# A change to a kernel

A Trainium2 kernel in raw Bass. Each change is traced through the code before it is run; then its result is given, and at the end why.

## The inputs

From the reference program:

~~~python
kernel_name = 'mk_seq_postln_d1_jaxref_r4_b1f5cf'
_drawn_inputs = setup_inputs
def setup_inputs(seed: int=0):
    np.random.seed(seed)
    _w = jnp.asarray
    def _L0_attn_setup():
        import jax, jax.numpy as jnp
        import numpy as np
        B, SQ, HIDDEN = (2, 512, 512)
        HEADS, GROUPS, KVC = (16, 4, 128)
        HPG = HEADS // GROUPS
        LAYER_INDEX = 1
        SCALE = KVC ** (-0.5)
        key = jax.random.key(seed)
        k1, k2, k3, k4 = jax.random.split(key, 4)
        return {'x': jax.random.normal(k1, (B, SQ, HIDDEN), jnp.float32), 'w_q': jax.random.normal(k2, (HIDDEN, HEADS * KVC), jnp.float32) * 0.02, 'w_kv': jax.random.normal(k3, (HIDDEN, 2 * GROUPS * KVC), jnp.float32) * 0.02, 'w_dense': jax.random.normal(k4, (HEADS * KVC, HIDDEN), jnp.float32) * 0.02}
    _L0_attn_in = _L0_attn_setup()
    def _L0_ffn_setup():
        import jax, jax.numpy as jnp
        import numpy as np
        D_MODEL = 512
        D_EXPERT = 2048
        EPS = 1e-08
        def ternary_quant(w):
            scale = jnp.mean(jnp.abs(w)) + EPS
            q = jnp.clip(jnp.round(w / scale), -1.0, 1.0) * scale
            return w + jax.lax.stop_gradient(q - w)
        key = jax.random.key(seed)
        k_x, k_up, k_gate, k_down = jax.random.split(key, 4)
        std_in = 1.0 / np.sqrt(D_MODEL)
        std_exp = 1.0 / np.sqrt(D_EXPERT)
        return {'x': jax.random.normal(k_x, (4, 512, D_MODEL), dtype=jnp.float32), 'W_up': jax.random.normal(k_up, (D_EXPERT, D_MODEL), dtype=jnp.float32) * std_in, 'W_gate': jax.random.normal(k_gate, (D_EXPERT, D_MODEL), dtype=jnp.float32) * std_in, 'W_down': jax.random.normal(k_down, (D_MODEL, D_EXPERT), dtype=jnp.float32) * std_exp}
    _L0_ffn_in = _L0_ffn_setup()
    _d = {'L0_attn_x': _L0_attn_in['x'], 'L0_attn_w_q': _L0_attn_in['w_q'], 'L0_attn_w_kv': _L0_attn_in['w_kv'], 'L0_attn_w_dense': _L0_attn_in['w_dense'], 'L0_ffn_W_up': _L0_ffn_in['W_up'], 'L0_ffn_W_gate': _L0_ffn_in['W_gate'], 'L0_ffn_W_down': _L0_ffn_in['W_down']}
    _x0 = _d['L0_attn_x']
    _d['L0_attn_x'] = jax.random.normal(jax.random.fold_in(jax.random.key(seed), 1), (4, 512, 512), dtype=_x0.dtype)
    del _x0
    return _d
def setup_inputs(seed=0):
    import zlib
    import numpy as np
    out = dict(_drawn_inputs(seed))
    spreads = {}
    factors = {'L0_attn_w_q': 6.013}
    for name, (base, spread) in spreads.items():
        noise = np.random.default_rng([zlib.crc32(name.encode()), seed]).standard_normal(out[name].shape)
        drawn = base * np.exp(spread * noise) if base else spread * noise
        out[name] = jnp.asarray(drawn.astype(out[name].dtype))
    for name, factor in factors.items():
        out[name] = (out[name] * factor).astype(out[name].dtype)
    return out
~~~

## The kernel

This version passes the check below. Parts that the changes do not touch are left out, as marked.

~~~python
from contextlib import ExitStack
import concourse.bass as bass
from concourse import mybir
F32 = mybir.dt.float32
F32R = mybir.dt.float32r
ALU = mybir.AluOpType
ACT = mybir.ActivationFunctionType
P = 128
B = 4
S = 512
D = 512
KT = D // P
G = 4
HPG = 4
# ... lines 15 to 19 left out
N = B * HPG
# ... lines 21 to 36 left out
def layer(nc, x, x_t, w_q, w_k, w_v, w_dense, w_up, w_gate, w_down, out):
    with ExitStack() as ctx:
# ... lines 39 to 48 left out
        wa_hi = sb("wa_hi", [P, HPG, KT * P], F32R)
        wa_lo = sb("wa_lo", [P, HPG, KT * P], F32R)
        with nc.sbuf_tensor("t_12", [P, 2 * HPG, D], F32) as t_12:
            pass
        wd_hi = sb("wd_hi", [P, HPG, D], F32R)
        wd_lo = sb("wd_lo", [P, HPG, D], F32R)
        wk_hi = sb("wk_hi", [P, KT * P], F32R)
        wk_lo = sb("wk_lo", [P, KT * P], F32R)
        raw = sb("raw", [P, RAW, 512])
# ... lines 58 to 74 left out
        mid_lo = sb("mid_lo", [P, 6, S], F32R)
        mask = sb("mask", [P, S], mybir.dt.bfloat16)
        ident = sb("ident", [P, P])
        ones = sb("ones", [P, P])
        rowmax = sb("rowmax", [P, 2, QT])
        negmax = sb("negmax", [P, 2, QT])
        rowsum = sb("rowsum", [P, 2, QT])
        rinv = sb("rinv", [P, 2, QT])
        abs_part = sb("abs_part", [P, 3, N])
        abs_sum = sb("abs_sum", [P, 4])
        scales = sb("scales", [P, 4])
        thr = sb("thr", [P, 4])
        nthr = sb("nthr", [P, 4])
        stats = sb("stats", [P, QT, 6])
        mv = sb("mv", [P, QT, 2])
        std = sb("std", [P, QT])
        rstd = sb("rstd", [P, QT])
        mv_end = sb("mv_end", [P, QT, 2])
        std_end = sb("std_end", [P, QT])
        rstd_end = sb("rstd_end", [P, QT])
        power = sb("power", [P, QT])
        shift = sb("shift", [P, QT])
        ps = ctx.enter_context(nc.psum_tensor("ps", [P, 8, 512], F32))
        flat = ps[:, :, :].rearrange("p a b -> p (a b)")
        K_BANK, Q_BANK, CTX_BANK = 3, 5, 6
        TURN_BANKS = (4, 3)
        UP_BANKS, GATE_BANKS, DOWN_BANKS, X1_BANKS = (0, 1), (5, 2), (6, 7, 3, 4), (3, 4)
        TOT = flat[:, S_PSUM[2] + 3 * P:S_PSUM[2] + 3 * P + 3]
        up_w = (stage[:, 0, 0, :], wk_hi[:], wa_hi[:, 0, :], wa_hi[:, 1, :])
        gate_w = (stage[:, 0, 1, :], wk_lo[:], wa_lo[:, 0, :], wa_lo[:, 1, :])
        down_w = (wa_hi[:, 2, :], wa_lo[:, 2, :], wa_hi[:, 3, :], wa_lo[:, 3, :])
        stats_slots = {8: (0, 1), 9: (2, 3)}
        aggregate_slot = 9
        norm_slots = {10: (0, 1), 11: (2, 3)}
        end_tern = {7: (0, 1), 11: (2, 3), 15: (4, 5)}
        below_slots = {6: 0, 7: 1, 8: 2, 10: 3, 12: 4, 13: 5}
        amid = {s: [] for s in range(G * N)}
        behind = {s: [] for s in range(G * N)}
        for b, t, s, at in ((0, 1, 0, behind), (0, 2, 0, behind), (0, 3, 0, behind), (1, 0, 1, amid), (1, 1, 1, behind),
                            (1, 2, 2, amid), (1, 3, 3, amid), (2, 0, 4, amid), (2, 1, 4, behind), (2, 2, 5, behind),
                            (2, 3, 8, behind), (3, 0, 9, amid), (3, 1, 9, behind), (3, 2, 12, behind),
                            (3, 3, 13, amid)):
            at[s].append(("v", b, t))
# ... lines 118 to 128 stand in the diff
        late = {s: behind[s - 1][-1:] if s else [("v", 0, 0)] for s in range(G * N + 1)}
        in_turn = [("v", 0, 0)] + [p for s in range(G * N) for p in amid[s] + behind[s]]
        turn_of = {p: r for r, p in enumerate(in_turn)}
        N_TURNS = len(in_turn)
        def turn_bank(p):
            return ps[:, TURN_BANKS[turn_of[p] % 2], :]
        x1_tiles = [(b, k) for b in range(B) for k in range(KT)]
        def resid_of(b):
            return (resid if b < 2 else resid_late)[:, b % 2 * QT:(b % 2 + 1) * QT, :]
        N_EARLY = KT
        late_x1 = {ET: (8, 9), ET + 1: (10, 11), 2 * ET + 1: (12, 13), 2 * ET + 2: (14, 15)}
        def x1_at(m):
            b, k = x1_tiles[m]
            return k, slice(b * S, (b + 1) * S), X1_BANKS[m % 2]
        sil = probs[:, 0:1024].rearrange("p (a s) -> p a s", a=2)
        hid = [raw[:, n, :] for n in (0, 1)]
        below = [raw[:, n, :] for n in (2, 3)]
        def mid_place(b, h):
            return (b % 2) * 2 + h if h < 2 else 2 + h
        def mid_of(b, h):
            return mid_hi[:, mid_place(b, h), :], mid_lo[:, mid_place(b, h), :]
        def hidden_of(c, b, et):
            place = (b % 2) * 4 + et if c == 0 or b < 2 else (et // 2 ^ c // (C - 1)) * 4 + b % 2 * 2 + et % 2
            if place in (2, 3):
                at = slice((place - 2) * S, (place - 1) * S)
                return pt_hi[:, 0, at], pt_lo[:, 0, at]
            place -= 2 if place > 3 else 0
            return mid_hi[:, place, :], mid_lo[:, place, :]
# ... lines 157 to 215 left out
        w_hi_done = sem("w_hi_done")
# ... lines 217 to 263 left out
        below_done = sem("below_done")
# ... lines 265 to 275 left out
        t_sum = sem("t_sum")
        t_hi_done = sem("t_hi_done")
        t_split = sem("t_split")
        a_summed = sem("a_summed")
        quad_made = sem("quad_made")
        part_copied = sem("part_copied")
        partial = sem("partial")
        fourth = sem("fourth")
        quad_silu = sem("quad_silu")
        quad_hid = sem("quad_hid")
        quad_hi = sem("quad_hi")
        quad_split = sem("quad_split")
        first = [("k", 0, 0)] + [("q", 0, h) for h in range(HPG)]
        x_pieces = [("x", b, k) for b in range(B) for k in range(KT)]
        v_pieces = [("v", 0, k) for k in range(KT)]
        current = [("d", 0, h) for h in range(HPG)]
        ahead = [("k", 1, 0)] + [("q", 1, h) for h in range(HPG)]
        PER_G = len(current) + len(ahead)
        N_FIRST = len(first)
        def order_of(piece, phase, g=0):
            return first.index(piece) if phase == "first" else N_FIRST + g * PER_G + (current + ahead).index(piece)
        def raw_of(i):
            return raw[:, i % RAW, :]
        def raw_wait(engine, i):
            engine.wait_ge(raw_landed[i % RAW], 16 * (i // RAW + 1))
        on_vector = [("k", 0, 0)] + x_pieces[:KT] + [("q", 0, 0)] + v_pieces[:2]
        on_pool_x = x_pieces[KT:]
        on_pool_w = v_pieces[2:] + first[2:]
# ... lines 304 to 312 stand in the diff
            if kind == "x":
                return resid[:, b % 2 * QT + k, :]
            if kind == "v":
                return (probs if k < 2 else turned)[:, k % 2 * S:(k % 2 + 1) * S]
            return raw_of(order_of(piece, "first"))
        def first_landed(engine, piece):
            kind, b, k = piece
            if kind == "x":
                engine.wait_ge(x_landed[b][k], 16)
            elif kind == "v":
                engine.wait_ge(wv_landed[k], 16)
            else:
                raw_wait(engine, order_of(piece, "first"))
        def parts(piece):
            kind, i, j = piece
            at = slice(i * S, (i + 1) * S)
            return {"x": lambda: (xt_hi[:, j, at], xt_lo[:, j, at]),
                    "k": lambda: (wk_hi[:], wk_lo[:]), "v": lambda: (wv_hi[:, j, :], wv_lo[:, j, :]),
                    "q": lambda: (wa_hi[:, j, :], wa_lo[:, j, :]),
                    "d": lambda: (wd_hi[:, j, :], wd_lo[:, j, :])}[kind]()
        def source(piece, g):
            kind, ahead_by, j = piece
            if kind == "x":
                return x_t[ahead_by, j]
            if kind == "v":
                return w_v[:, :, j * P:(j + 1) * P].rearrange("g p c -> p g c")
            return w_k[g + ahead_by] if kind == "k" else {"q": w_q, "d": w_dense}[kind][g + ahead_by, j]
        LANDED0 = 16 * (3 * N // FRAW)
# ... lines 341 to 344 left out
        def _(sp):
# ... lines 346 to 370 left out
                    sp.wait_ge(turn_freed, START + turn_of[p] + 1)
                    sp.dma_start(v_aside[b][:, :, t, :], stage[:, (b * QT + t) % 2, :, :].bitcast(F32)).then_inc(v_sent[b][t], 16)
            def fetch_v(k, t):
                g, b = divmod(k, B)
                if g == 0:
                    sp.wait_ge(v_sent[b][t], 16)
                sp.wait_ge(ctx_ready, START + k * HPG)
                sp.dma_start(vals[:, :, t * P:(t + 1) * P].bitcast(F32),
                             v_aside[b][:, :, t, g * P:(g + 1) * P]).then_inc(v_landed, 16)
            def send(head, pairs, par):
                sp.wait_ge(turn_landed[par], 16 * TURNS * (pairs + 1))
                sp.sem_inc(sp_passed, 1)
                sp.wait_ge(turn_done, head + 1)
                sp.dma_start(aside[par], turned[:]).then_inc(turn_sent[par], 16)
            def read_back(head, pairs, par):
                sp.wait_ge(ctx_ready, START + head // 2 * 2)
                sp.sem_inc(sp_passed, 1)
                sp.wait_ge(turn_sent[par], 16 * (pairs + 1))
                for kb in range(4):
                    sp.dma_start(
                        in_quarters(pt_lo[32 * kb:32 * kb + 32, par, :], 0, PER_A).bitcast(F32),
                        aside[par].rearrange("(a s) (kb c) -> kb s a c", a=4, kb=4)[kb]).then_inc(turn_landed[par], 16)
            def load_ffn(m, at):
                w, et = order0[m]
                sp.dma_start(fraw[:, at % FRAW, :], (w_up, w_gate)[w][0, et]).then_inc(fraw_landed[at % FRAW], 16)
            order0 = [(w, et) for et in range(ET) for w in (0, 1)]
            loads = {1: (0, 1), 2: (2, 3), 6: (4,), 7: (5,), 8: (6,), 9: (7,), 11: (8,)}
            tern_loads = {8: (3, 4), 12: (5, 6)}
# ... lines 399 to 405 stand in the diff
                    i = order_of(piece, "loop", g)
                    sp.wait_ge(w_split, i - RAW + 1)
                    sp.dma_start(raw_of(i), source(piece, g)).then_inc(raw_landed[i % RAW], 16)
                for n in range(N):
                    head = g * N + n
                    for p in late[head]:
                        keep_v(p)
                    if g > G - 2:
# ... lines 414 to 425 stand in the diff
                            sp.wait_ge(x_split_pool, KT)
                            for piece in x_pieces[3 * KT:]:
                                load_first(piece)
                    for k, t in fetches.get(head, ()):
                        fetch_v(k, t)
                    for b, t in resid_loads.get(head, ()):
                        if b < 2:
                            sp.wait_ge(x_split_pool, (b + 2) * KT)
                        else:
                            sp.wait_ge(turn_ready, turn_of["v", B - 1, QT - 1] + 1)
                        sp.dma_start(resid_of(b)[:, t, :], x_nat[b][:, t, :]).then_inc(resid_loaded[b][t], 16)
                    for m in loads.get(n, ()):
                        if m < len(current):
                            load(m)
                        else:
                            if g < G - 1:
                                load(m)
                    if n == 0:
                        if g > G - 2:
                            sp.wait_ge(abs_done, 3 * N)
                            for m in range(FRAW):
                                load_ffn(m, m)
            sp.wait_ge(tern_done, 2 * ET - FRAW)
            load_ffn(2 * ET - 1, 2 * ET - 1)
            for c in range(C):
                for m in range(3 * ET):
                    at = 2 * ET + m
                    if m < ET:
# ... lines 454 to 469 left out
        def _(pool):
# ... lines 471 to 502 left out
            def pt_low(head, par):
                for half, (lo, hi) in enumerate(HALVES):
                    pool.wait_ge(pt_hi_done, START + head * 2 + half + 1)
                    to = in_quarters(pt_lo[:, par, :], lo, hi)
                    nc.gpsimd.tensor_tensor(to, to.bitcast(F32), in_quarters(pt_hi[:, par, :], lo, hi).bitcast(F32),
                                            ALU.subtract).then_inc(pt_split, 1)
            def one_over_std(at, tiles, before, mv, std, rstd):
                pool.wait_ge(stats_done, tiles)
                nc.gpsimd.tensor_scalar(std[:, at], mv[:, at, 1], LN_EPS, None, ALU.add).then_inc(std_done, 1)
                pool.wait_ge(std_done, before + 1)
                nc.gpsimd.tensor_tensor(rstd[:, at], std[:, at], power[:, at], ALU.pow).then_inc(rstd_done, 1)
            def batch_one_over_std(batches):
                one_over_std(slice(0, QT), (batches + 1) * QT, batches, mv, std, rstd)
                nc.gpsimd.tensor_scalar(shift[:], mv[:, :, 0], -1.0, None, ALU.mult).then_inc(negated, 1)
                pool.wait_ge(negated, batches + 1)
                pool.wait_ge(rstd_done, batches + 1)
                nc.gpsimd.tensor_tensor(shift[:], shift[:], rstd[:], ALU.mult).then_inc(shift_done, 1)
            def compare_below(which, base, m, pieces):
                pool.wait_ge(fraw_landed[m % FRAW], base + LANDED0 + 16 * (m // FRAW + 1))
                if m >= len(below):
                    pool.wait_ge(tern_done, pieces - len(below) + 1)
                wait_apart()
                nc.gpsimd.tensor_scalar(below[m % len(below)], fraw[:, m % FRAW, :], nthr[:, which:which + 1], None,
                                        ALU.is_lt).then_inc(below_done, 1)
            def below_early(n):
                if n in below_slots:
                    m = below_slots[n]
                    if m == 0:
                        pool.wait_ge(step, 4)
                    compare_below(m % 2, 0, m, m)
            for g in range(G):
# ... lines 534 to 542 stand in the diff
                                split_x(m)
                    if n in now_of(g):
                        for m in now_of(g)[n]:
                            weight(current[m], "loop", g, g * PER_G + NW_FIRST + m + 1)
                    if n in then:
                        if g < G - 1:
                            for m in then[n]:
                                weight(ahead[m], "loop", g, g * PER_G + NW_FIRST + 4 + m + 1)
                    for m in end_of(g).get(n, ()):
                        weight(current[m], "loop", g, g * PER_G + NW_FIRST + m + 1)
# ... lines 553 to 558 stand in the diff
            pt_low(G * N - 2, 0)
            pt_low(G * N - 1, 1)
            batch_one_over_std(2)
            def t_sums(k):
                n = 8 * k
                def add(to, a, b, op, after=0):
                    if after:
                        pool.wait_ge(t_sum, n + after)
                    nc.gpsimd.tensor_tensor(to, a, b, op).then_inc(t_sum, 1)
                def parts_of(row, b):
                    hi, lo = b_of(row, b)
                    return hi[:, k, :].bitcast(F32), lo[:, k, :].bitcast(F32)
                lo1, lo2, lo4 = (t[2][:, k, :] for t in (t1, t2, t4))
                add(work[:, 0, :], *parts_of(0, 3), ALU.add)
                add(work[:, 1, :], *parts_of(1, 3), ALU.add)
                add(lo1, *parts_of(0, 2), ALU.add)
                add(lo4, *parts_of(1, 2), ALU.add)
                add(work[:, 2 + k, :], work[:, 1, :], work[:, 0, :], ALU.subtract, 2)
                add(lo1, work[:, 0, :], lo1, ALU.subtract, 3)
                add(lo2, work[:, 1, :], lo1, ALU.subtract, 6)
                add(lo4, lo4, lo2, ALU.subtract, 7)
            def compare_first(c, m):
                compare_below(m % 2, c * PER_C, m, c * 3 * ET + m)
            def a_sums(c, p):
                n = 8 * quad_no(c, p)
                def add(to, a, b, op, after=0):
                    if after:
                        pool.wait_ge(a_summed, after)
                    nc.gpsimd.tensor_tensor(to, a.bitcast(F32), b.bitcast(F32), op).then_inc(a_summed, 1)
# ... lines 588 to 671 left out
        def _(act):
# ... lines 673 to 695 left out
            def pieces_high(g, n):
# ... lines 697 to 701 left out
                if g < G - 1:
                    for m in then.get(n, ()):
# ... lines 704 to 706 left out
                        else:
                            act.wait_ge(q_ready, g * N + N - HPG + j + 1)
# ... lines 709 to 718 left out
            def turn_high(p):
                kind, b, t = p
                if kind == "k":
                    act.wait_ge(turn_ready, turn_of[p] + 1)
                    act.wait_ge(scores_ready, (b * B + t) * HPG * 3)
# ... lines 724 to 733 left out
            def pt_high(pairs, par):
                act.wait_ge(turn_landed[par], 16 * TURNS * (pairs + 2))
                for lo, hi in HALVES:
                    copy(in_quarters(pt_hi[:, par, :], lo, hi),
                         in_quarters(pt_lo[:, par, :], lo, hi).bitcast(F32)).then_inc(pt_hi_done, 1)
            def ctx_evacuate(pair, b, h):
                act.wait_ge(ctx_ready, START + 2 * pair + 2)
                for half in (0, 1):
                    for par in (0, 1):
                        copy(in_fours(mid_of(b, h + par)[0], half), ctx_of(half, par)).then_inc(ctx_hi, 1)
# ... lines 744 to 746 left out
            def load_ffn(at, n):
                c, et = divmod(n, ET)
# ... lines 749 to 770 left out
            def hidden_high(c, u):
                b, et = divmod(u, ET)
# ... lines 773 to 785 left out
                m = 2 * n + w
                act.wait_ge(quad_made, 7 * m + (1, 3, 4)[i])
                if w:
                    if i < 2:
                        act.wait_ge(partial, 4 * m - 2 + i)
                    if i:
                        act.wait_ge(fourth, 3 * m)
                elif n:
                    if i == 1:
                        act.wait_ge(fourth, 3 * m)
                    else:
                        act.wait_ge(quad_hid, 4 * n if i else 4 * n - 3)
                bank = (QUAD_UP, QUAD_GATE)[w][(0, 2, 3)[i]]
                copy(work[:, (0, 2, 3)[i], :], ps[:, bank, :]).then_inc(part_copied, 1)
            def quad_sil_of(n, i):
                nc.scalar.activation(quad_sil[i], quad_sil[i], ACT.Silu, scale=scales[:, 0:1]).then_inc(quad_silu, 1)
            def quad_high(c, p, i):
                act.wait_ge(quad_hid, 4 * quad_no(c, p) + i + 1)
                copy(hidden_of(c, 2 + i // 2, 2 * p + i % 2)[0], quad_sil[i]).then_inc(quad_hi, 1)
            def quad_rest(c, p):
                n = quad_no(c, p)
                for i in (0, 1, 2):
                    act.wait_ge(partial, 8 * n + i + 2)
                    quad_sil_of(n, i)
                part_copy(n, 1, 0)
                act.wait_ge(fourth, 6 * n + 3)
                quad_sil_of(n, 3)
                part_copy(n, 1, 1)
                part_copy(n, 1, 2)
# ... lines 815 to 823 stand in the diff
                        nc.scalar.activation(t, t, ACT.Exp, bias=negmax[:, n % 2, i:i + 1], scale=SCALE,
                                             accum_out=rowsum[:, n % 2, i:i + 1]).then_inc(exp_done, 1)
                        if i == 1:
                            if n < N - 1 or g < G - 1:
                                next_q(g, n)
                    if g < G - 1:
                        m = g * N + n
                        act.wait_ge(fraw_landed[m % FRAW], 16 * (m // FRAW + 1))
                        nc.scalar.activation(fraw[:, m % FRAW, :], fraw[:, m % FRAW, :], ACT.Abs,
                                             accum_out=abs_part[:, g, n:n + 1]).then_inc(abs_done, 1)
                        if m + FRAW - 1 < 3 * N:
                            act.wait_ge(abs_done, m)
                            load_ffn(*divmod(m + FRAW - 1, N))
                    pieces_high(g, n)
                    if g > G - 2:
                        if n in norm_slots:
# ... lines 840 to 850 stand in the diff
            act.wait_ge(turn_done, G * N)
            silu(0, 0)
            pt_high(G * N // 2 - 1, 0)
            pt_high(G * N // 2 - 1, 1)
            act.wait_ge(turn_ready, turn_of["out", G * B - 2, QT - 1] + 1)
            hidden_high(0, 0)
            silu(0, 1)
            hidden_high(0, 1)
            normalise(1)
            silu(0, 2)
            ctx_evacuate(G * N // 2 - 1, B - 1, HPG - 2)
            hidden_high(0, 2)
            silu(0, 3)
            for m in (KT, KT + 1):
                x1_high(m)
            hidden_high(0, 3)
            for m in (KT + 2, KT + 3):
                x1_high(m)
            normalise(2)
            for u in range(ET, N):
                silu(0, u)
                hidden_high(0, u)
                for m in late_x1.get(u, ()):
                    x1_high(m)
                if u == ET + 3:
                    normalise(3)
            for c in range(1, C):
                if c > 1:
# ... lines 879 to 910 left out
        def _(dve):
# ... lines 912 to 930 left out
            def ctx_low(pair, b, h):
                for half in (0, 1):
                    dve.wait_ge(ctx_hi, START + 4 * pair + 2 * half + 2)
                    for par in (0, 1):
                        hi, lo = mid_of(b, h + par)
                        last = low(in_fours(lo, half), ctx_of(half, par), in_fours(hi, half))
                        if half:
                            last.then_inc(ctx_split, 1)
# ... lines 939 to 984 left out
            def first_ternary(m):
                et, w = divmod(m, 2)
                if et == 1:
                    dve.wait_ge(turn_ready, turn_of["k", G - 1, B - 1] + 1)
                elif et > 1:
                    dve.wait_ge(q_ready, (G - 1) * N + N - HPG + et - 1)
# ... lines 991 to 997 left out
            def gap_ffn(n):
                if n == HPG:
                    ffn_scales()
                if n in stats_slots:
                    dve.wait_ge(turn_freed, START + turn_of["out", (G - 1) * B, stats_slots[n][-1]] + 1)
                    batch_stats(0, stats_slots[n])
                if n == aggregate_slot:
# ... lines 1005 to 1016 left out
                if quads_ahead(c, u) is not None:
                    dve.wait_ge(quad_split, 4 * quads_ahead(c, u) + 2 + 2 * (u % 2))
                elif u >= 2:
                    dve.wait_ge(hid_split, START + unit(c, u) - 1)
                nc.vector.tensor_tensor(hid[u % 2], ps[:, GATE_BANKS[u % 2], :], sil[:, u % 2, :],
                                        ALU.mult).then_inc(hid_done, 1)
            def hidden_low(c, u):
                b, et = divmod(u, ET)
                dve.wait_ge(hid_hi, unit(c, u) + 1)
                hi, lo = hidden_of(c, b, et)
                low(lo, hid[u % 2], hi).then_inc(hid_split, 1)
            def reciprocal(head, par, i):
                dve.wait_ge(exp_done, head * 4 + i + 1)
                nc.vector.reciprocal(rinv[:, par, i:i + 1], rowsum[:, par, i:i + 1]).then_inc(rinv_done, 1)
            def divide(head, par, i):
                dve.wait_ge(rinv_done, head * 4 + i + 1)
                t = probs[:, S_SBUF[i]:S_SBUF[i] + P * (i + 1)]
                nc.vector.tensor_scalar(t, t, rinv[:, par, i:i + 1], None, ALU.mult).then_inc(normed, 1)
            def turn(head, par, i):
                dve.wait_ge(normed, START + head * 4 + i + 1)
                for js in RUNS[i]:
                    at = S_SBUF[i] + P * js[0]
                    place = PAIRS[js[0]] + i - js[0]
                    step = PAIRS[js[-1]] - js[-1] - PAIRS[js[0]] + js[0]
                    to = turned[:].rearrange("p (kb c r) -> p c kb r", kb=4, r=32)
                    to = to[:, place:place + step + 1:step, :, :] if step else to[:, place:place + 1, :, :]
                    last = nc.vector.transpose(to, probs[:, at:at + P * len(js)].rearrange(
                        "p (j kb k) -> p j kb k", kb=4, k=32))
                return last
# ... lines 1046 to 1052 stand in the diff
                    nc.vector.tensor_tensor(first, flat[:, S_PSUM[0] + P:S_PSUM[0] + 2 * P], mask[:, S - P:S],
                                            ALU.add).then_inc(tile0_masked, 1)
                    for i in (1, 0, 2, 3):
                        w = P * (i + 1)
                        if i != 1:
                            if i:
                                dve.wait_ge(scores_ready, head * 3 + i)
                            else:
                                dve.wait_ge(tile0_masked, head + 1)
                            dve.sem_inc(dve_passed, 1)
                        nc.vector.tensor_tensor_reduce(
                            out=probs[:, S_SBUF[i]:S_SBUF[i] + w], in0=flat[:, S_PSUM[i]:S_PSUM[i] + w],
                            in1=mask[:, S - w:S] if i else first, scale=1.0, scalar=NEG, op0=ALU.add, op1=ALU.max,
                            accum_out=rowmax[:, par, i:i + 1]).then_inc(masked, 1)
                    dve.wait_ge(masked, START + head * 4 + 4)
                    nc.vector.tensor_scalar(negmax[:, par, :], rowmax[:, par, :], -SCALE, None,
                                            ALU.mult).then_inc(negmax_done, 1)
                    for p in late[head]:
                        free_bank(p)
                    if g > G - 2:
                        gap_ffn(n)
                    reciprocal(head, par, 0)
                    reciprocal(head, par, 1)
                    divide(head, par, 0)
                    divide(head, par, 1)
                    if n < N - 1 or g < G - 1:
                        next_q(g, n)
                    reciprocal(head, par, 2)
                    if head:
                        dve.wait_ge(turn_sent[1 - par], 16 * ((head - 1) // 2 + 1))
                    turn(head, par, 0)
                    divide(head, par, 2)
                    turn(head, par, 1)
                    reciprocal(head, par, 3)
                    turn(head, par, 2)
                    divide(head, par, 3)
                    turn(head, par, 3).then_inc(turn_done, 1)
                    if g > G - 2 and n == N - 1:
                        for m in end_tern[n]:
# ... lines 1092 to 1099 stand in the diff
                dve.wait_ge(down_ready, START + tiles)
                r = resid_of(b)[:, t, :]
                nc.vector.scalar_tensor_tensor(r, ps[:, bank, :], scales[:, 3:4], r,
                                               ALU.mult, ALU.add).then_inc(down_added, 1)
            batch_stats(1)
            batch_aggregate(1)
            first_ternary(6)
            first_ternary(7)
            hidden(0, 0)
            free_bank(late[G * N][0])
            hidden_low(0, 0)
            hidden(0, 1)
            hidden_low(0, 1)
            dve.wait_ge(turn_freed, START + N_TURNS)
            batch_stats(2)
            hidden(0, 2)
            ctx_low(G * N // 2 - 1, B - 1, HPG - 2)
            hidden_low(0, 2)
            for m in (KT, KT + 1):
                x1_low(m)
            hidden(0, 3)
            hidden_low(0, 3)
            batch_aggregate(2)
            for t in range(QT):
                if t == 2:
                    for m in (KT + 2, KT + 3):
                        x1_low(m)
                dve.wait_ge(out_ready, START + t + 1)
# ... lines 1128 to 1144 left out
            for u in range(ET, N):
                b, et = divmod(u, ET)
# ... lines 1147 to 1289 left out
        def _(pe):
# ... lines 1291 to 1310 left out
            def pv(pair):
                pe.wait_ge(v_landed, 16 * QT * (2 * pair // HPG + 1))
                pe.wait_ge(ctx_split, START + 2 * pair)
                for part, (pt, done, halves) in enumerate(((pt_hi, pt_hi_done, (0, 1)), (pt_lo, pt_split, (0,)))):
                    moving = pt[:, :, :].rearrange("p h (a c) -> p h a c", a=4)
                    for j in range(QT):
                        if j < 2:
                            pe.wait_ge(done, START + pair * 4 + 2 + j + 1)
                        for half in halves:
                            for bank in (0, 1)[j // 2:]:
                                i = max(j, 2 * bank)
                                width = 32 * (2 * bank + 2 - i)
                                of = 32 * (PAIRS[j] + i - j)
                                to = ps[:, CTX_BANK + bank, :].rearrange("p (h a c) -> p h a c", h=2, a=4)
                                last = mm(to[:, :, :, 2 * 32 - width:], vals[:, half, j * P:(j + 1) * P],
                                          moving[:, :, :, of:of + width], start=part + half + j == 0,
                                          stop=part == 1 and j == 2 * bank + 1)
                last.then_inc(ctx_ready, 2)
            def out_tile(to, b, t):
                at = slice(t * P, (t + 1) * P)
                return product(to, [
                    t for h in range(HPG) for t in (
# ... lines 1333 to 1345 left out
            def take_turn(p):
# ... lines 1347 to 1361 left out
                else:
                    if t == 0:
                        pe.wait_ge(ctx_split, START + (k + 1) * HPG)
                        if k % B == 0:
                            pe.wait_ge(wd_split, (k // B + 1) * HPG)
# ... lines 1367 to 1396 left out
            def up(u):
                b, et = divmod(u, ET)
                half_of(UP_BANKS[u % 2], up_w[et], b).then_inc(up_ready, 1)
            def gate(u):
                b, et = divmod(u, ET)
                half_of(GATE_BANKS[u % 2], gate_w[et], b).then_inc(gate_ready, 1)
            for g in range(G):
                for n in range(N):
                    b, h = divmod(n, HPG)
# ... lines 1406 to 1411 left out
                    pe.wait_ge(masked, START + (g * N + n) * 4)
                    if g > G - 2 and n == HPG:
                        pe.wait_ge(tot_done, 1)
                        mm(TOT, ones[:], abs_sum[:, 0:3], start=True, stop=True).then_inc(tot_ready, 1)
                    if g > G - 2 and n == HPG + 1:
                        pe.wait_ge(step, 1)
                    for i in TILE_ORDER:
                        at, w = slice(i * P, (i + 1) * P), P * (i + 1)
                        to = flat[:, S_PSUM[i]:S_PSUM[i] + w]
                        if i == 0:
                            mm(flat[:, S_PSUM[0]:S_PSUM[0] + 2 * P].rearrange("p (a s) -> p a s", a=2), qt_hi[:, at],
                               kt[:, :, 0:P], start=True, stop=False)
                            mm(to, qt_lo[:, at], kt[:, 0, 0:P], start=False, stop=True)
                            continue
                        last = product(to, [(qt_hi[:, at], kt[:, 0, 0:w]), (qt_hi[:, at], kt[:, 1, 0:w]),
                                            (qt_lo[:, at], kt[:, 0, 0:w])])
                        last.then_inc(scores_ready, 1)
                    def next_q():
                        nb, nh = divmod((n + 1) % N, HPG)
                        if nh == 0:
                            x_of(nb)
                        if nb == 0:
                            pe.wait_ge(wq_split, (g + (1 if n == N - 1 else 0)) * HPG + nh + 1)
                        q_project(nb, nh)
                    if n < N - 1:
                        next_q()
                    else:
                        if g < G - 1:
# ... lines 1440 to 1447 stand in the diff
                        pe.wait_ge(masked, START + G * N * 4)
                        up(0)
# ... lines 1450 to 1455 stand in the diff
            pe.wait_ge(tern_done, 6)
            pe.wait_ge(hid_done, START + 1)
            up(2)
            gate(2)
            pv(G * N // 2 - 1)
            pe.wait_ge(tern_done, 8)
            pe.wait_ge(hid_done, START + 2)
            up(3)
            gate(3)
            pe.wait_ge(turn_freed, START + N_TURNS)
            for m in (KT, KT + 1):
                x1_transpose(m)
            pe.wait_ge(ctx_split, START + G * N)
            for t in range(QT):
                if t == 2:
                    for m in (KT + 2, KT + 3):
                        x1_transpose(m)
                if t >= 2:
                    pe.wait_ge(out_added, START + t - 1)
                out_tile(ps[:, DOWN_BANKS[t % 2], :], B - 1, t).then_inc(out_ready, 1)
            def down(bank, c, b, t, ets=range(ET)):
                at = slice(t * P, (t + 1) * P)
                for et in ets:
                    for half, v in enumerate(hidden_of(c, b, et)):
                        last = mm(ps[:, bank, :], v[:, at], down_w[et],
                                  start=et + half == 0, stop=et == ET - 1 and half == 1)
                return last
            def down_tiles(c, b, tiles):
# ... lines 1484 to 1486 left out
            def up_and_gate(c, u):
                b, et = divmod(u, ET)
# ... lines 1489 to 1533 left out
            for u in range(ET, N):
                b, et = divmod(u, ET)
# ... lines 1536 to 1545 left out
            for c in range(1, C):
                for u in range(2 * ET if c < C - 1 else ET):
                    b, et = divmod(u, ET)
# ... lines 1549 to 1583 left out
def kernel(**inputs):
# ... lines 1585 to 1591 left out
    arrays = {
        "x": x,
        "x_t": np.ascontiguousarray(np.asarray(x).transpose(0, 2, 1).reshape(B, KT, P, S)),
        "w_q": by_column(inputs["L0_attn_w_q"], G * HPG).reshape(G, HPG, P, KT * P),
        "w_k": by_column(w_kv[:, :G * DH], G),
        "w_v": by_column(w_kv[:, G * DH:], G),
        "w_dense": np.ascontiguousarray(inputs["L0_attn_w_dense"]).reshape(G, HPG, P, D),
# ... lines 1599 to 1603 left out
    args = [nc.dram_tensor(f"in_{name}", a.shape, mybir.dt.from_np(a.dtype), kind="ExternalInput").ap()
            for name, a in arrays.items()]
    args.append(nc.dram_tensor("out", (B, S, D), F32, kind="ExternalOutput").ap())
# ... lines 1607 to 1609 left out
~~~

## The check

Each version is built for the chip and then run in the instruction-level simulator with its race detector on. The run must end, and the outputs must be finite and agree with the reference within bounds. A version can fail by a data race, a semaphore race, a deadlock, NaN or inf, wrong values, a read of memory that it has not written, or a refusal by the build. The simulator fills memory that was never written with NaN and refuses most reads of bytes that still belong to an earlier tile. The race detector takes semaphore waits and drains, with what follows from them, as order. Queue order serves between TensorE's matmuls and transposes, except in the row-tile case below; on another engine it does not order a compute instruction's write after an earlier compute instruction's read, whatever the distance. It also counts as data races, when nothing orders them, two engines on one PSUM bank and 32-partition quadrant, reads included; two matmuls from different row tiles of one tiling mode into one bank and quadrant; and two Pool instructions in which different Q7 cores both read or both write the same 16 partitions, the cores being counted from each operand's start partition. A wait on an engine's compute instruction covers its earlier compute instructions. Most reads of SBUF or PSUM bytes last written under another tensor's name are refused, padding included.

## Change 1, to the kernel above

~~~diff
--- before.py
+++ after.py
@@ -118,11 +118,14 @@
         for g, b in [(g, b) for g in range(G) for b in range(B)][1:]:
             behind[(g * B + b) * HPG - 2].append(("k", g, b))
         for k in range(G * B - 1):
-            s = k * HPG + HPG + 2
+            s = k * HPG + HPG + 3
             amid[s].append(("out", k, 0))
-            amid[s + 1].append(("out", k, 1))
-            behind[s + 1].append(("out", k, 2))
-            (amid[s + 2].insert(0, ("out", k, 3)) if k < G * B - 2 else behind[s + 1].append(("out", k, 3)))
+            if k < G * B - 2:
+                amid[s + 1].append(("out", k, 1))
+                behind[s + 1].append(("out", k, 2))
+                amid[s + 2].insert(0, ("out", k, 3))
+            else:
+                behind[s] += [("out", k, t) for t in (1, 2, 3)]
         for kt_, s, at in ((0, 12, behind), (1, 13, amid), (2, 13, behind), (3, 14, behind)):
             at[(G - 1) * N + s].append(("x", 0, kt_))
         soon = {s: amid[s] + behind[s][:-1] for s in range(G * N)}
@@ -304,9 +307,9 @@
         NW_FIRST = len(on_pool_w)
         first_x = {1: (4, 5), 2: (6,), 3: (7,), 4: (8,), 5: (9,), 6: (10,), 7: (11,)}
         def now_of(g):
-            return {5: (2, 3)} if g else {4: (0, 1), 5: (2, 3)}
+            return {6: (2, 3)} if g else {4: (0, 1), 5: (2, 3)}
         def end_of(g):
-            return {4: (0, 1)} if g else {}
+            return {5: (0, 1)} if g else {}
         then = {11: (0,), 12: (1,), 13: (2,), 14: (3,), 15: (4,)}
         def staged(piece):
             kind, b, k = piece
@@ -399,7 +402,7 @@
             resid_loads = {4 + t: ((0, t),) for t in range(QT)} | {8 + t: ((1, t),) for t in range(QT)}
             resid_loads |= {13: ((2, 0), (2, 1)), 14: ((2, 2),), 15: ((2, 3),)}
             resid_loads |= {16 + t: ((3, t),) for t in range(QT)}
-            fetches = {k * HPG + 1 + t // 2: ((k, t // 2 * 2), (k, t // 2 * 2 + 1)) for k in range(G * B) for t in (0, 2)}
+            fetches = {k * HPG + 2 + t // 2: ((k, t // 2 * 2), (k, t // 2 * 2 + 1)) for k in range(G * B) for t in (0, 2)}
             for g in range(G):
                 def load(m):
                     piece = (current + ahead)[m]
@@ -414,12 +417,15 @@
                         for m in tern_loads.get(n, ()):
                             sp.wait_ge(tern_done, m - FRAW + 1)
                             load_ffn(m, m)
-                    if n % 2:
+                    if n % 2 == 0 and head:
+                        read_back(head - 2, head // 2 - 1, 0)
+                        read_back(head - 1, head // 2 - 1, 1)
+                    if head == G * N - 1:
                         read_back(head - 1, head // 2, 0)
                     send(head, head // 2, n % 2)
                     for p in soon[head]:
                         keep_v(p)
-                    if n % 2:
+                    if head == G * N - 1:
                         read_back(head, head // 2, 1)
                     if n == 0:
                         if g < 1:
@@ -534,9 +540,8 @@
                 for n in range(N):
                     if g > G - 2:
                         below_early(n)
-                    if n % 2 == 0 and g * N + n:
-                        pt_low(g * N + n - 2, 0)
-                        pt_low(g * N + n - 1, 1)
+                    if n % 2 and g * N + n > 1:
+                        pt_low(g * N + n - 2, 1)
                     if n in first_x:
                         if g < 1:
                             for m in first_x[n]:
@@ -553,6 +558,8 @@
                     if g > G - 2:
                         if n == aggregate_slot:
                             batch_one_over_std(0)
+                    if n % 2 == 0 and g * N + n:
+                        pt_low(g * N + n - 2, 0)
             for m in (6, 7):
                 compare_below(m % 2, 0, m, m)
             batch_one_over_std(1)
@@ -815,9 +822,13 @@
             for g in range(G):
                 for n in range(N):
                     b, h = divmod(n, HPG)
-                    done_b, done_h = divmod((n - 2) % N, HPG)
+                    done_b, done_h = divmod((n - 4) % N, HPG)
                     for p in late[g * N + n]:
                         turn_high(p)
+                    if n % 2 == 0 and g * N + n > 2:
+                        ctx_evacuate((g * N + n) // 2 - 2, done_b, done_h)
+                    if n % 2 and g * N + n > 1:
+                        pt_high((g * N + n - 3) // 2, 1)
                     act.wait_ge(negmax_done, g * N + n + 1)
                     for i in TILE_ORDER:
                         t = probs[:, S_SBUF[i]:S_SBUF[i] + P * (i + 1)]
@@ -840,11 +851,10 @@
                             normalise(0, norm_slots[n])
                     for p in amid[g * N + n]:
                         turn_high(p)
-                    if n % 2 and g * N + n > 1:
-                        ctx_evacuate((g * N + n - 3) // 2, done_b, done_h - 1)
+                    if g * N + n == G * N - 1:
+                        ctx_evacuate(G * N // 2 - 2, B - 1, 0)
                     if n % 2 == 0 and g * N + n:
                         pt_high((g * N + n) // 2 - 1, 0)
-                        pt_high((g * N + n) // 2 - 1, 1)
                     for p in behind[g * N + n][:-1]:
                         turn_high(p)
                     end_high(g, n)
@@ -1046,7 +1056,7 @@
             for g in range(G):
                 for n in range(N):
                     b, h = divmod(n, HPG)
-                    done_b, done_h = divmod((n - 2) % N, HPG)
+                    done_b, done_h = divmod((n - 4) % N, HPG)
                     head, par = g * N + n, n % 2
                     dve.wait_ge(scores_ready, head * 3 + 1)
                     first = probs[:, S_SBUF[0]:S_SBUF[0] + P]
@@ -1092,8 +1102,10 @@
                             first_ternary(m)
                     for p in soon[head]:
                         free_bank(p)
-                    if n % 2 and head > 1:
-                        ctx_low((head - 3) // 2, done_b, done_h - 1)
+                    if n % 2 == 0 and head > 2:
+                        ctx_low(head // 2 - 2, done_b, done_h)
+                    if head == G * N - 1:
+                        ctx_low(G * N // 2 - 2, B - 1, 0)
                     if g > G - 2:
                         end_ffn(n)
             def add_down(tiles, b, t, bank):
@@ -1440,8 +1452,8 @@
                             next_q()
                     for p in amid[g * N + n]:
                         take_turn(p)
-                    if n % 2 and g * N + n > 1:
-                        pv((g * N + n - 3) // 2)
+                    if g * N + n == G * N - 1:
+                        pv(G * N // 2 - 2)
                     if g > G - 2 and n == N - 1:
                         pe.wait_ge(turn_freed, START + turn_of["x", 0, KT - 1] + 1)
                         pe.wait_ge(tern_done, 2)
@@ -1450,6 +1462,8 @@
                         gate(0)
                     for p in behind[g * N + n]:
                         take_turn(p)
+                    if n % 2 and 1 < g * N + n < G * N - 1:
+                        pv((g * N + n - 3) // 2)
             pe.wait_ge(tern_done, 4)
             up(1)
             gate(1)
~~~

### Trace

1. The hunks, in order.
- Turn schedule: the "out" turns of batch k start at s = 4k+7 instead of 4k+6. For k = 14 turns 1..3 go into `behind[s]`. Touches TURN_BANKS 4 and 3, `turn_of`, `turn_freed`.
- `now_of`/`end_of`: dense-weight splits one head later (`wd_hi`, `wd_lo`).
- `fetches`: keys change from k*4+1+t//2 to k*4+2+t//2 (`vals`, `v_landed`).
- SP loop: `read_back` of a pair moves from its odd head to the next even head, before `send`; head 63 keeps the old form (`pt_lo`, `aside`, `turn_landed`).
- Pool: `pt_low` of par 1 at the start of odd heads, par 0 at the end of even heads (`pt_split`).
- ACT: `ctx_evacuate` at the start of even heads, par 1 of `pt_high` at the start of odd heads, and a special evacuation at head 63 (`ctx_hi`, `pt_hi_done`).
- DVE: `ctx_low` at even heads, plus head 63 (`ctx_split`).
- PE: `pv` moves behind the `behind` turns, except at head 63, where it stays before them (CTX_BANK 6 and 7, `ctx_ready`).

2. Pair bookkeeping for `read_back`. At SP head 2 the calls are `read_back(0, 0, 0)` and `read_back(1, 0, 1)`; at head 62 they are `read_back(60, 30, 0)` and `read_back(61, 30, 1)`; head 63 makes pair 31. All 32 pairs are read back once. `send(2, 1, 0)` waits `turn_landed[0]` for two rounds, and the read-back that supplies the second round is now issued just before it in the same head. Par 1 likewise precedes `send(3, 1, 1)`. That closes on the order of the SP program.

3. Does overwriting `pt_lo` for pair p wait for its readers? `sp.wait_ge(ctx_ready, START + head // 2 * 2)` with head = 2p asks for p calls of `pv`, so `pv(p-1)` has ended. On PE, `pv(p-1)` stands at the end of head 2p+1, and SP needs it in head 2p+2. `pt_high` reads only after `turn_landed`, so its write of `pt_hi` inherits the same order. Pair 0 needs START+0, which holds at once.

4. `pt_high` and `pt_low` counts. ACT gives pair 0 par 0 at head 2 and par 1 at head 3 ((3-3)//2 = 0); pair 30 at heads 62 and 63; pair 31 after the loop. `pt_hi_done` rises 2 per call in the same order as before. Pool: `pt_low(0, 0)` at head 2, `pt_low(1, 1)` at head 3, then 60 at 62 and 61 at 63. Its wait START + head*2 + half + 1 matches that order. `pv(0)` at the end of PE head 3 asks up to START+4, so both pars are covered.

5. `ctx_evacuate` and `ctx_low`. At head 4 the pair is 4//2-2 = 0 with (done_b, done_h) = divmod(0, 4) = (0, 0). At head 62 the pair is 29, and (62-4)%16 = 10 gives (2, 2), which is correct. At head 63 pair 30 gets (B-1, 0). ACT at head 4 stands before the Exps and waits `ctx_ready` START+2, from `pv(0)` at PE head 3; `pv(0)` needs `pt_high(0, 1)` from ACT head 3. No cycle there. The overwrite of the CTX banks by the next `pv` waits `ctx_split`, START + 2*pair; the DVE low passes supply it one even head earlier in DVE program order. That count fits.

6. `fetch_v`, ordinary trips. For k = 0 the keys are 2: t = 0, 1 and 3: t = 2, 3. The generator takes t in (0, 2), so t//2 is 0 or 1, and the second key is 4k+3. `pv(0)` stands at the end of PE head 3 and waits `v_landed` 16*QT*(0//4+1), i.e. all four pieces. SP issues t = 2, 3 in head 3 after `send(3)`, which waits `turn_done` 4. DVE reaches that after scores and `next_q`, which PE issues before `pv`. Head 3 has no read-back in front of the fetch, so the trip advances. A middle trip, k = 7: fetches at heads 30 and 31; `pv(14)` at the end of head 31 needs 16*4*8 = 512. The read-back of pair 14 was in head 30 and asked START+28, `pv(13)`, at PE head 29. This also advances.

7. The last trip, k = 15: keys are 62 (t = 0, 1) and 63 (t = 2, 3). `pv(30)` runs at PE head 63 and waits `pe.wait_ge(v_landed, 16 * QT * (2 * pair // HPG + 1))` = 16*4*(60//4+1) = 1024. All the printed fetches give 16 batches * 4 pieces * 16 = 1024, so both pieces of key 63 are required. Does anything on SP in head 63 precede them and depend on `pv(30)`?

8. SP head 63 begins, after its late `keep_v`, with `if head == G * N - 1: read_back(head - 1, head // 2, 0)`, i.e. `read_back(62, 31, 0)`. Its first line waits `ctx_ready` >= START + 62//2*2 = START+62. Each `pv` adds 2 (`last.then_inc(ctx_ready, 2)`), so pairs 0..30, 31 calls, are needed; the last one is `pv(30)`. Only after that come `send(63)`, the soon `keep_v`, `read_back(63, 31, 1)`, and then `for k, t in fetches.get(head, ())`. SP therefore stops before issuing the fetch that `pv(30)` needs.

9. Could START hide the gap? `ctx_evacuate` asks START+2*pair+2 after pair's own `pv`, so START is the value before pair 0, and START+62 really means `pv(30)`. Could another increment feed `v_landed`? The printed one is in `fetch_v` alone, and the target uses every one of its 64 calls. With the old keys the k = 15 pieces went at heads 61 and 62, ahead of the head-63 read-back, so the old order had no such cycle. The cycle now is PE `pv(30)` → SP fetch (15, 2) → SP `read_back(62)` → PE `pv(30)`. `pv(31)` lies further on in the PE program and cannot help.

10. Remaining places, briefly. "out" for k = 14: s = 63, turn 0 in amid, 1..3 in behind; each waits `ctx_split` START+60, from pairs up to 29, whose low pass is at DVE head 62. `now_of` moves to head 6 and `end_of` to head 5, while the first "out" turn of a later group moves to 4k+7, so the splits remain ahead. The interior of `weight` and of parts of `take_turn` is left out; nothing rests on it. No new operand or memory space appears, so legality is unchanged.

11. Weighing. The printed waits for pairs 0 to 29 line up. The wait cycle of step 9 depends on no timing: SP executes its waits in program order and PE cannot pass `v_landed` 1024. The forecast is that the run stops in head 63, with SP on `ctx_ready` and PE on `v_landed`.

Verdict before the run: it deadlocks (chance of passing: 3 in 100).

### Result

The version failed with a data race.

~~~text
RaceCondition: Single-core race (core 0)
READ(raw) without proper synchronization with prior op WRITE(raw) which is Pool instruction #162, but this READ is only synchronized with Pool instructions through #159.
Prior Instruction I-1553 :  PL TensorScalarPtr out=[dt.float32@raw_set+1024:[[2048, 128], [1, 512]]] in=[dt.float32@fraw_set:[[1536, 128], [1, 512]], dt.float32@nthr_set:[[4, 128], [1, 1]]] op0=AluOpType.is_lt reverse0=False op1=AluOpType.bypass reverse1=False apply_transpose=False is_tensor_scalar_addr=False is_scalar_tensor_tensor=False is_tensor_tensor_scan=False negate_second_output=False  update:S[below_done]++1
Current Instruction I-3160 : ACT TensorCopy wait:S[raw_landed2]>=144 out=[dt.float32r@wd_hi_set+1024:[[2048, 128], [1, 512]]] in=[dt.float32@raw_set+1024:[[2048, 128], [1, 512]]]  update:S[w_hi_done]++1
~~~

## Trying a fix

ACT's TensorCopy reads `raw[:, 2, :]` into `wd_hi[:, 2, :]` (144 = 16*(34//4+1), so `current[2]` of g = 3); Pool's unordered prior `is_lt` wrote that slot, `below[0]`. Moving `now_of` to {6: (2, 3)} put head 6's `below_early` before that split. The comparison must follow the splits, whose likely `w_hi_done` wait orders ACT's read; postponing m = 0 and m = 1 by whole heads risks DVE's head-7 ternaries.

Two later places are also mended. DVE `gap_ffn(8)` and `gap_ffn(9)` wait for batch 12's "out" turns 1 and 3, now in `soon` of heads 56 and 57, which DVE likely frees only afterwards. Step 9's SP/PE cycle still stands: key 63's fetches follow the read-back that waits for `pv(30)`.

~~~diff
--- before.py
+++ after.py
@@ -104,6 +104,6 @@
         gate_w = (stage[:, 0, 1, :], wk_lo[:], wa_lo[:, 0, :], wa_lo[:, 1, :])
         down_w = (wa_hi[:, 2, :], wa_lo[:, 2, :], wa_hi[:, 3, :], wa_lo[:, 3, :])
-        stats_slots = {8: (0, 1), 9: (2, 3)}
-        aggregate_slot = 9
+        stats_slots = {9: (0, 1), 10: (2, 3)}
+        aggregate_slot = 10
         norm_slots = {10: (0, 1), 11: (2, 3)}
         end_tern = {7: (0, 1), 11: (2, 3), 15: (4, 5)}
@@ -404,4 +404,5 @@
             resid_loads |= {16 + t: ((3, t),) for t in range(QT)}
             fetches = {k * HPG + 2 + t // 2: ((k, t // 2 * 2), (k, t // 2 * 2 + 1)) for k in range(G * B) for t in (0, 2)}
+            fetches[G * N - 2] += fetches.pop(G * N - 1)
             for g in range(G):
                 def load(m):
@@ -539,6 +540,4 @@
             for g in range(G):
                 for n in range(N):
-                    if g > G - 2:
-                        below_early(n)
                     if n % 2 and g * N + n > 1:
                         pt_low(g * N + n - 2, 1)
@@ -557,4 +556,5 @@
                         weight(current[m], "loop", g, g * PER_G + NW_FIRST + m + 1)
                     if g > G - 2:
+                        below_early(n)
                         if n == aggregate_slot:
                             batch_one_over_std(0)
~~~

Pool now overwrites the slot only after `weight` for pieces 2 and 3, restoring the old sequence. The statistics follow their turns by one head, still before ACT's head-10 normalisation can finish. All four last fetches leave in head 62, needing only `pv(29)`, so `v_landed` reaches 1024. The main risks are `wait_apart`, `free_bank` and `normalise`, whose bodies are left out, and a later fault that the early stop hid. A pass is more likely than not. Chance of passing: 74 in 100.

The patched version passed the check.

The pass confirms the repaired order; no hunk ran alone, so the hunks for `stats_slots` and `fetches` are not proven needed, and no chip ran the patched version. It cures the fault and keeps the change, giving up the comparison's place ahead of head 6's splits and one head of slack before normalisation. "needing only `pv(29)`" is too narrow: `send(62)`, which waits `turn_done` 63, stands before those fetches. The `stats_slots` hunk rests on left-out `free_bank`, and the moved comparison on a wait in left-out `weight`.

## Why change 1 failed

By the check's rule, a read and a write of the same bytes on two engines need an order between them that follows from semaphore waits or drains, and nothing ordered ACT's copy before Pool's comparison. Before the change, the split of head 5 preceded the comparison of head 6 in Pool's program, likely behind a wait on ACT inside the left-out `weight`. A chip would be harmed too: the code lets a mask replace weight data still to be split.

The trace in hindsight. No step visited the meeting of `now_of` with `below_early`. Step 1 noted "dense-weight splits one head later (`wd_hi`, `wd_lo`)" and omitted the splits' source, `raw`, and that group 0's splits do not move. Step 10 closed the move with "so the splits remain ahead", testing only the "out" turns that consume the result. Its remark on the left-out `weight`, "nothing rests on it", was false, since the order of ACT's copy against the comparison rests on it. Its "each waits `ctx_split` START+60" was also inexact: the printed wait stands under `if t == 0:`, and turns 1 to 3 only follow turn 0 in PE's program. The alias `below = [raw[:, n, :] for n in (2, 3)]`, `below_slots = {6: 0, ...}` and the place of `below_early(n)` at the top of the Pool loop showed the meeting.

Steps 7 to 9 hold on recount, so the cycle was likely real, but no run reached it: the race comes at head 54. Step 11's forecast that the run stops in head 63 was therefore false. The patched version lacks the cycle, since `fetches[G * N - 2] += fetches.pop(G * N - 1)` issues those pieces in head 62, where `ctx_ready` START+60 is enough.

The trace also did not visit `gap_ffn`. With the later "out" turns, `gap_ffn(8)` in DVE head 56 waits `turn_freed` for ("out", 12, 1), which now lies in `amid[56]`, while DVE calls `free_bank` for that turn only at the end of the same head. If `free_bank`, whose body is left out, is what raises `turn_freed`, that is a likely stop before head 63.

To carry over. When a change delays the consumer of a ring slot, look up every other name that aliases the slot and check that its next writer is still ordered, by waits or drains and what follows from them, after the delayed readers.
